# Vector-engine setup order: input layernorm and weight folding moved between the by-source and by-destination edge passes, with the matching store order on the sync queue

A Trainium2 kernel in raw Bass, reviewed for correctness before it was run.

## The reference

~~~python
import numpy as np
import jax
import jax.numpy as jnp
def _softmax(x, axis=-1):
    return jax.nn.softmax(x, axis=axis)
def _gelu(x):
    return jax.nn.gelu(x, approximate=True)
def _silu(x):
    return jax.nn.silu(x)
def _sigmoid(x):
    return jax.nn.sigmoid(x)
def _layernorm(x, axis=-1, eps=1e-05):
    m = jnp.mean(x, axis=axis, keepdims=True)
    v = jnp.var(x, axis=axis, keepdims=True)
    return (x - m) / jnp.sqrt(v + eps)
def _scatter_add(tgt, idx, src, axis=0):
    return tgt.at[idx].add(src)
def _segment_sum(src, seg, n):
    return jax.ops.segment_sum(src, seg, n)
kernel_name = 'mk_gnn_ffn_d1_gnn_r16_b48b6b'
def setup_inputs(seed: int=0):
    np.random.seed(seed)
    _w = jnp.asarray
    def _rec_inputs():
        import jax
        import jax.numpy as jnp
        _gk = jax.random.key(seed)
        x = -0.0003713 + 1 * jax.random.normal(jax.random.fold_in(_gk, 1), (3125, 256), jnp.float32)
        _s = jax.random.randint(jax.random.fold_in(_gk, 2), (25000,), 0, 3125, jnp.int32)
        _d = jax.random.randint(jax.random.fold_in(_gk, 3), (25000,), 0, 3125, jnp.int32)
        _loop = jnp.arange(3125, dtype=jnp.int32)
        src = jnp.concatenate([_s, _d, _loop])
        dst = jnp.concatenate([_d, _s, _loop])
        _o = jnp.argsort(dst, stable=True)
        src = src[_o]
        dst = dst[_o]
        edge_attr_256 = -2.25437e-05 + 0.999858 * jax.random.normal(jax.random.fold_in(_gk, 11), (53125, 256), jnp.float32)
        return (x, src, dst, edge_attr_256)
    x, src, dst, edge_attr_256 = _rec_inputs()
    def _L0_gnn_setup():
        import jax, jax.numpy as jnp
        import numpy as np
        N_NODES = 3125
        N_EDGES = 15625
        EMBED_DIM = 256
        LEAKY_SLOPE = 0.01
        LN_EPS = 1e-05
        def _calc_messages(H, E, idx, W, b):
            Hh = H[idx]
            raw = jnp.concatenate([Hh, E, Hh + E, Hh * E], axis=1)
            return raw @ W.T + b
        key = jax.random.key(seed)
        ks = jax.random.split(key, 6)
        d = EMBED_DIM
        H = jax.random.normal(ks[0], (N_NODES, d), dtype=jnp.float32)
        E = jax.random.normal(ks[1], (N_EDGES, d), dtype=jnp.float32)
        ht = jax.random.randint(ks[2], (N_EDGES, 2), 0, N_NODES, dtype=jnp.int32)
        scale = 1.0 / np.sqrt(4 * d)
        W_fwd = jax.random.normal(ks[3], (d, 4 * d), dtype=jnp.float32) * scale
        W_back = jax.random.normal(ks[4], (d, 4 * d), dtype=jnp.float32) * scale
        b_fwd = jnp.zeros((d,), dtype=jnp.float32)
        b_back = jnp.zeros((d,), dtype=jnp.float32)
        gamma = jnp.ones((d,), dtype=jnp.float32)
        beta = jnp.zeros((d,), dtype=jnp.float32)
        return {'H': H, 'E': E, 'ht': ht, 'W_fwd': W_fwd, 'b_fwd': b_fwd, 'W_back': W_back, 'b_back': b_back, 'gamma': gamma, 'beta': beta}
    _L0_gnn_all = _L0_gnn_setup()
    _L0_gnn_in = {k: v for k, v in _L0_gnn_all.items() if k in ('W_fwd', 'b_fwd', 'W_back', 'b_back', 'gamma', 'beta')}
    del _L0_gnn_all
    def _L0_ffn_setup():
        import jax, jax.numpy as jnp
        import numpy as np
        B, K, D = (512, 16, 256)
        E = 32
        H = int(D * 0.25)
        key = jax.random.key(seed)
        ks = jax.random.split(key, 7)
        d_rs = D ** (-0.5)
        h_rs = H ** (-0.5)
        x = jax.random.normal(ks[0], (B, K, D), dtype=jnp.float32)
        router_w = jax.random.uniform(ks[1], (E, D), jnp.float32, -d_rs, d_rs)
        router_b = jax.random.uniform(ks[2], (E,), jnp.float32, -d_rs, d_rs)
        W1 = jax.random.uniform(ks[3], (E, D, H), jnp.float32, -h_rs, h_rs)
        b1 = jax.random.uniform(ks[4], (E, H), jnp.float32, -h_rs, h_rs)
        W2 = jax.random.uniform(ks[5], (E, H, D), jnp.float32, -d_rs, d_rs)
        b2 = jax.random.uniform(ks[6], (E, D), jnp.float32, -d_rs, d_rs)
        return {'x': x, 'router_w': router_w, 'router_b': router_b, 'W1': W1, 'b1': b1, 'W2': W2, 'b2': b2}
    _L0_ffn_all = _L0_ffn_setup()
    _L0_ffn_in = {k: v for k, v in _L0_ffn_all.items() if k in ('router_w', 'router_b', 'W1', 'b1', 'W2', 'b2')}
    del _L0_ffn_all
    return {'x': x, 'src': src, 'dst': dst, 'edge_attr_256': edge_attr_256, 'L0_gnn_W_fwd': _L0_gnn_in['W_fwd'], 'L0_gnn_b_fwd': _L0_gnn_in['b_fwd'], 'L0_gnn_W_back': _L0_gnn_in['W_back'], 'L0_gnn_b_back': _L0_gnn_in['b_back'], 'L0_gnn_gamma': _L0_gnn_in['gamma'], 'L0_gnn_beta': _L0_gnn_in['beta'], 'L0_ffn_router_w': _L0_ffn_in['router_w'], 'L0_ffn_router_b': _L0_ffn_in['router_b'], 'L0_ffn_W1': _L0_ffn_in['W1'], 'L0_ffn_b1': _L0_ffn_in['b1'], 'L0_ffn_W2': _L0_ffn_in['W2'], 'L0_ffn_b2': _L0_ffn_in['b2']}
def reference(x, src, dst, edge_attr_256, L0_gnn_W_fwd, L0_gnn_b_fwd, L0_gnn_W_back, L0_gnn_b_back, L0_gnn_gamma, L0_gnn_beta, L0_ffn_router_w, L0_ffn_router_b, L0_ffn_W1, L0_ffn_b1, L0_ffn_W2, L0_ffn_b2):
    import jax
    import jax.numpy as jnp
    def _L0_gnn_ref(H, E, ht, W_fwd, b_fwd, W_back, b_back, gamma, beta):
        import jax, jax.numpy as jnp
        import numpy as np
        N_NODES = 3125
        N_EDGES = 15625
        EMBED_DIM = 256
        LEAKY_SLOPE = 0.01
        LN_EPS = 1e-05
        def _calc_messages(H, E, idx, W, b):
            Hh = H[idx]
            raw = jnp.concatenate([Hh, E, Hh + E, Hh * E], axis=1)
            return raw @ W.T + b
        n = H.shape[0]
        heads = ht[:, 0]
        tails = ht[:, 1]
        messages_fwd = _calc_messages(H, E, heads, W_fwd, b_fwd)
        messages_back = _calc_messages(H, E, tails, W_back, b_back)
        msg_dst = jnp.concatenate([tails, heads])
        messages = jnp.concatenate([messages_fwd, messages_back], axis=0)
        agg = jax.ops.segment_sum(messages, msg_dst, num_segments=n)
        cnt = jax.ops.segment_sum(jnp.ones((messages.shape[0],), dtype=messages.dtype), msg_dst, num_segments=n)
        agg = agg / jnp.maximum(cnt, 1.0)[:, None]
        x = jax.nn.leaky_relu(agg, LEAKY_SLOPE) + H
        mu = jnp.mean(x, axis=-1, keepdims=True)
        var = jnp.var(x, axis=-1, keepdims=True)
        out = (x - mu) * jax.lax.rsqrt(var + LN_EPS) * gamma + beta
        return out
    def _L0_ffn_ref(x, router_w, router_b, W1, b1, W2, b2):
        import jax, jax.numpy as jnp
        import numpy as np
        B, K, D = (512, 16, 256)
        E = 32
        H = int(D * 0.25)
        xf = x.reshape(-1, D)
        logits = xf @ router_w.T + router_b
        idx = jnp.argmax(logits, axis=-1)
        w1t = jnp.take(W1, idx, axis=0)
        h = jnp.einsum('nd,ndh->nh', xf, w1t) + jnp.take(b1, idx, axis=0)
        h = jax.nn.relu(h)
        w2t = jnp.take(W2, idx, axis=0)
        out = jnp.einsum('nh,nhd->nd', h, w2t) + jnp.take(b2, idx, axis=0)
        out = jax.nn.relu(out)
        return out.reshape(x.shape)
    edge_index_t = jnp.stack([src, dst], axis=1)
    x = x + _L0_gnn_ref(_layernorm(x, axis=-1), edge_attr_256, edge_index_t, L0_gnn_W_fwd, L0_gnn_b_fwd, L0_gnn_W_back, L0_gnn_b_back, L0_gnn_gamma, L0_gnn_beta)
    x = x + _L0_ffn_ref(_layernorm(x, axis=-1)[None], L0_ffn_router_w, L0_ffn_router_b, L0_ffn_W1, L0_ffn_b1, L0_ffn_W2, L0_ffn_b2)[0]
    return x
_drawn_inputs = setup_inputs
def setup_inputs(seed=0):
    import zlib
    import numpy as np
    out = dict(_drawn_inputs(seed))
    spreads = {'L0_gnn_b_fwd': (0.0, 0.376),
     'L0_gnn_b_back': (0.0, 0.339),
     'L0_gnn_gamma': (1.0, 0.2),
     'L0_gnn_beta': (0.0, 0.1)}
    factors = {'L0_ffn_b1': 8.0, 'L0_ffn_b2': 4.555}
    for name, (base, spread) in spreads.items():
        noise = np.random.default_rng([zlib.crc32(name.encode()), seed]).standard_normal(out[name].shape)
        drawn = base * np.exp(spread * noise) if base else spread * noise
        out[name] = jnp.asarray(drawn.astype(out[name].dtype))
    for name, factor in factors.items():
        out[name] = (out[name] * factor).astype(out[name].dtype)
    return out
~~~

## The kernel before

This version passed the check below.

Parts that the change does not touch are left out, as marked.

~~~python
import concourse.bass as bass
from concourse import mybir
from contextlib import ExitStack
F32, I32, U16, BF16 = mybir.dt.float32, mybir.dt.int32, mybir.dt.uint16, mybir.dt.bfloat16
ALU = mybir.AluOpType
ACT = mybir.ActivationFunctionType
AX = mybir.AxisListType
P = 128
N, D = 3125, 256
E = 53125
RP, RC = 125, 425
NBLK = (N + P - 1) // P
TAIL = N - (NBLK - 1) * P
UNROLL = 8
RING = 4
TILES = -(-((E + NBLK * (P - 1)) // P) // UNROLL) * UNROLL
GROUPS = TILES // UNROLL
SLOTS = P * TILES
SW = 3 * D + 1
SB = 2 * SW
NX, NH, SLOPE, EPS = 32, 64, 0.01, 1e-5
FT = (N + NX * (P - 1)) // P
ES = 4
W_AT = 2 * D
W_LEN = 2 * NH + D
B1_AT = W_AT + 2 * W_LEN
NONE = -1048576.0
FULL = E // P
XS = 2 * D + 6
DST, KEY, EDGE, SRC, SLOT, NDST = range(6)
SENT = D + 2
TO, FROM = 0, 1
def gnn_ffn(nc, x, src, dst, edge, w_fwd, b_fwd, w_back, b_back, gamma, beta,
# ... lines 34 to 36 left out
    with ctx:
        def sb(name, cols, dt=F32, rows=P):
            return ctx.enter_context(nc.sbuf_tensor(name, [rows, cols], dt))
        def sem(name):
            return ctx.enter_context(nc.semaphore(name))
        def dram(name, shape, dt=F32):
            return nc.dram_tensor(name, shape, dt, kind="Internal").ap()
        h_dram = dram("h_rows", (NBLK * P, D))
        to_dram = dram("to_table", (SLOTS + E, 6), I32)
        from_dram = dram("rows_by_src", (SLOTS, SENT))
# ... lines 47 to 50 left out
        def carve(cols, dt=F32):
# ... lines 52 to 57 left out
            return v if dt == F32 else v.bitcast(dt)
        x_sb = carve(NBLK * D)
        h_sb = carve(NBLK * D)
        keys = carve(2 * RC, I32)
        next_i = carve(RC, I32)
# ... lines 63 to 82 left out
        S = arena[:, :].rearrange("p (b w) -> p b w", b=NBLK)
        w_gnn = sb("w_gnn", 2 * 6 * D)
        rows = sb("rows", 940 + 3 * FT)
        X = sb("X", UNROLL * XS)
        PROH = sb("PROH", RING * (D + 1 + P))
        PR = PROH[:, 0:RING * (D + 1)]
        OH = PROH[:, RING * (D + 1):]
# ... lines 90 to 107 left out
        flag_i = sb("flag_i", 1, I32, 1)
        w_raw = X[:, 0:2 * 2 * 4 * D]
        Xv = X[:, :].rearrange("p (u w) -> p u w", u=UNROLL)
        Xi = X[:, :].bitcast(I32).rearrange("p (u w) -> p u w", u=UNROLL)
# ... lines 112 to 117 left out
        ST = X[:, 0:2 * 6 * P].rearrange("p (d k n) -> p d k n", d=2, k=6)
# ... lines 119 to 133 left out
        M = w_gnn[:, 0:NX * NBLK]
# ... lines 135 to 141 left out
        ps = [ctx.enter_context(nc.psum_tensor(f"ps{i}", [P, 1024], F32)) for i in range(4)]
        x_in, keys_in, next_in, w_in = sem("x_in"), sem("keys_in"), sem("next_in"), sem("w_in")
        const_ready = sem("const_ready")
        meta_id = sem("meta_id")
        v_step = sem("v_step")
        std_ready, var_ready = sem("std_ready"), sem("var_ready")
        h_ready, h_out = sem("h_ready"), sem("h_out")
        stats_done = sem("stats_done")
        init_out = sem("init_out")
        xs_init = sem("xs_init")
# ... lines 152 to 163 left out
        flag_ready = sem("flag_ready")
        wsum_ready, wt_ready, wt_read = sem("wsum_ready"), sem("wt_ready"), sem("wt_read")
        meta_in = [sem(f"meta_in{u}") for u in range(UNROLL)]
        late_done, key_dst_done, key_done = sem("late_done"), sem("key_dst_done"), sem("key_done")
# ... lines 168 to 194 left out
        tiles_known = sem("tiles_known")
        ones_row = sem("ones_row")
        y_in = [sem(f"y_in{s}") for s in range(4)]
        out_ready = sem("out_ready")
        out_done = [sem(f"out_done{s}") for s in range(4)]
        f_h_ps = [ps[s][:, 512:512 + NH] for s in range(ES)]
        f_hT_ps = [ps[s][0:NH, 512 + NH:512 + NH + P] for s in range(ES)]
        f_o_ps = [ps[s][:, 512 + NH + P:512 + NH + P + D] for s in range(ES)]
        tot_ps = [ps[d][:, 0:NBLK] for d in range(2)]
        base_ps = [ps[d][:, 512:512 + NBLK] for d in range(2)]
        dis_ps = ps[2][:, 512:513]
        DEPTH = 6
        def has(i, lag):
            return not isinstance(i, int) or 0 <= i - lag < NBLK
        block = ctx.enter_context(nc.Block())
        @block.sync
        def _(sp):
            for i, k in ((FROM, src), (TO, dst)):
                sp.dma_start(keys[0:RP, i * RC:(i + 1) * RC],
                             k.rearrange("(p c) -> p c", c=RC)).then_inc(keys_in, 16)
            sp.wait_ge(const_ready, 13)
            xs = x_sb.rearrange("p (b d) -> p b d", b=NBLK)
            sp.dma_start(xs[:, 0:NBLK - 1, :],
                         x[0:(NBLK - 1) * P, :].rearrange("(b p) d -> p b d", p=P)).then_inc(x_in, 16)
            sp.dma_start(xs[0:TAIL, NBLK - 1, :], x[(NBLK - 1) * P:N, :]).then_inc(x_in, 16)
            sp.wait_ge(meta_id, 3)
            sp.dma_start(to_dram[0:SLOTS, :].rearrange("(p t) f -> p (t f)", p=P), to_init).then_inc(init_out, 16)
            last = (RP - 1) * RC
            sp.dma_start(next_i[0:RP - 1, :], dst[1:last + 1].rearrange("(p c) -> p c", c=RC)).then_inc(next_in, 16)
            sp.dma_start(next_i[RP - 1:RP, 0:RC - 1],
                         dst[last + 1:E].rearrange("(a c) -> a c", a=1)).then_inc(next_in, 16)
            wr = w_raw.rearrange("p (d o i) -> p d o i", d=2, o=2)
            for i, w in ((TO, w_fwd), (FROM, w_back)):
                sp.dma_start(wr[:, i], w.rearrange("(o p) i -> p o i", p=P)).then_inc(w_in, 16)
            sp.dma_start(from_dram[FULL * P:SLOTS, :].rearrange("(a p) w -> p a w", p=P),
                         empty.rearrange("p (a w) -> p a w", a=1).broadcast_to([P, TILES - FULL, SENT])).then_inc(from_init, 16)
            sp.wait_ge(last_known, 1)
            with sp.Fori(0, NBLK) as b:
                row = nc.values_load(last_row_i[0:1, bass.ds(b, 1)], engines=[mybir.EngineType.SP], min_val=0,
                                     max_val=SLOTS - P, skip_runtime_bounds_check_because="clamped when computed")
                sp.wait_ge(from_init, 16 * b + 16)
                sp.dma_start(from_dram[bass.ds(row, P), :], empty).then_inc(from_init, 16)
            sp.wait_ge(meta_ready, 1)
            sp.dma_start(to_dram[SLOTS:SLOTS + E, :].rearrange("(p c) f -> p (c f)", p=RP),
                         meta[0:RP, :]).then_inc(linear_out, 16)
            sp.wait_ge(h_ready, 1)
            sp.dma_start(h_dram.rearrange("(b p) d -> p b d", p=P),
                         h_sb.rearrange("p (b d) -> p b d", b=NBLK)).then_inc(h_out, 16)
            for c in range(D // P):
                sp.dma_start(xs_dram[:, c * P:(c + 1) * P].rearrange("(a p) w -> p a w", p=P),
                             ones_m[:, :].rearrange("p (a w) -> p a w", a=1).broadcast_to([P, FT, P])).then_inc(xs_init, 16)
            sp.wait_ge(tables_done, 1)
            sp.wait_ge(wt_read, 6)
            sp.wait_ge(flag_ready, 1)
            sp.wait_ge(linear_out, 16)
            def load_tiles(k, with_edges):
                assert 2 * UNROLL == 16
                k16 = 16 * k if isinstance(k, int) else sp.snap(16 * k)
                for h in range(0, UNROLL, 4):
                    _, row = nc.values_load_multi_w_load_instructions(
                        tile_rows_i[0:1, bass.ds(k16 + 2 * h, 8)], engines=[mybir.EngineType.SP],
                        min_val=0, max_val=SLOTS + E - P,
                        skip_runtime_bounds_check_because="clamped to the tables when computed")
                    for u in range(h, h + 4):
                        sp.wait_ge(mm_done, k * UNROLL + u + 1)
                        if not isinstance(k, int):
                            sp.wait_ge(sent[u], k16)
                        sp.dma_start(Xi[:, u, 2 * D:], to_dram[bass.ds(row[2 * (u - h) + 1], P), :]).then_inc(meta_in[u], 16)
                        if with_edges:
                            e0 = nc.s_assert_within(row[2 * (u - h)], 0, E - P, skip_runtime_bounds_check_because="clamped "
                                                    "to the edges when computed")
                            sp.dma_start(Xv[:, u, D:2 * D], edge[bass.ds(e0, P), :]).then_inc(edges_in[u], 16)
            sorted_reg = nc.values_load(flag_i[0:1, 0:1], engines=[mybir.EngineType.SP], min_val=0, max_val=1,
                                        skip_runtime_bounds_check_because="a comparison's 0 or 1")
            with sp.If(sorted_reg == 1):
                load_tiles(0, True)
                with sp.Fori(1, GROUPS) as k:
                    load_tiles(k, True)
            with sp.If(sorted_reg == 0):
                load_tiles(0, False)
                with sp.Fori(1, GROUPS) as k:
                    load_tiles(k, False)
            for u in range(UNROLL):
                sp.wait_ge(sent[u], 16 * GROUPS)
            with sp.Fori(GROUPS, 2 * GROUPS) as k:
                for u in range(UNROLL):
                    sp.wait_ge(mm_done, k * UNROLL + u + 1)
                    sp.dma_start(Xv[:, u, D:2 * D + 2],
                                 from_dram[bass.ds((k - GROUPS) * (UNROLL * P) + u * P, P), :]).then_inc(meta_in[u], 16)
            sp.wait_ge(loop_done, 1)
# ... lines 285 to 303 left out
            def rows_of(b1_):
# ... lines 305 to 307 left out
                sp.wait_ge(staged, b1_)
                sp.dma_start(arena[:, bass.ds(b * SB + D, D)], h_dram[bass.ds(b * P, P), :]).then_inc(hx_in, 16)
                sp.dma_start(arena[0:n, bass.ds(b * SB + 2 * D, D)], x[bass.ds(b * P, n), :]).then_inc(hx_in, 16)
            with sp.Fori(1, NX // 2 + 5) as b1_:
# ... lines 312 to 328 left out
        def _(g):
            g.memset(x_sb.rearrange("p (b d) -> p b d", b=NBLK)[:, NBLK - 1, :], 0.0).then_inc(const_ready, 1)
            g.memset(next_i, 1 << 24).then_inc(const_ready, 1)
            g.iota(iota_f[:, :], pattern=[[1, P]], base=0, channel_multiplier=0,
# ... lines 333 to 362 left out
            with g.If(sorted_reg == 0):
                for c in range(RC):
                    g.indirect_dma_start(
                        out=to_dram[:, :], out_offset=bass.IndirectOffsetOnAxis(ap=slot_id[0:RP, c:c + 1], axis=0),
                        in_=mt[0:RP, c, :], in_offset=None).then_inc(to_out, 16)
                g.wait_ge(to_out, 16 * RC)
            g.wait_ge(h_out, 16)
            g.wait_ge(from_init, 16 * (NBLK + 1))
            g.nop().then_inc(tables_done, 1)
            g.wait_ge(wt_read, 6)
            def gather(u, word, table_rows, at_, signal):
                g.indirect_dma_start(out=Xv[:, u, at_:at_ + D], out_offset=None, in_=table_rows[:, :],
                                     in_offset=bass.IndirectOffsetOnAxis(
                                         ap=Xi[:, u, 2 * D + word:2 * D + word + 1], axis=0)).then_inc(signal, 16)
            def send(u, loads):
# ... lines 378 to 380 left out
                g.indirect_dma_start(out=from_dram[:, :], out_offset=bass.IndirectOffsetOnAxis(
                    ap=slot_to[:, u:u + 1], axis=0),
                    in_=Xv[:, u, D:D + SENT], in_offset=None, bounds_check=SLOTS - 1, oob_is_err=False).then_inc(sent[u], 16)
            def first_pass(gather_edges):
                with g.Fori(16, 16 * GROUPS + 1, 16) as loads:
                    for u in range(UNROLL):
                        g.wait_ge(const_ready, 15)
                        g.wait_ge(meta_in[u], loads)
                        if gather_edges:
                            gather(u, EDGE, edge, D, edges_in[u])
                        gather(u, SRC, h_dram, 0, got[u])
                        if u >= 3:
                            send(u - 3, loads)
# ... lines 394 to 399 left out
            with g.Fori(16 * (GROUPS + 1), 16 * 2 * GROUPS + 1, 16) as loads:
                for u in range(UNROLL):
                    g.wait_ge(const_ready, 15)
                    g.wait_ge(meta_in[u], loads)
                    gather(u, DST, h_dram, 0, got[u])
            g.wait_ge(rows_in, 16 * 6)
            g.nop().then_inc(xb_ready, 1)
            with g.Fori(1, NBLK + 1) as b1_:
                b = b1_ - 1
# ... lines 409 to 413 left out
            for b in range(NBLK):
                n = P if b < NBLK - 1 else TAIL
                g.indirect_dma_start(
                    out=xs_dram[:, :], out_offset=bass.IndirectOffsetOnAxis(ap=slot_xi[0:n, b:b + 1], axis=0),
                    in_=S[0:n, b, D:2 * D], in_offset=None).then_inc(xs_out, 16)
            for s in range(ES):
                g.wait_ge(ys_out[s], 16 * (FT // ES))
            for b in range(NBLK):
# ... lines 422 to 424 left out
                g.indirect_dma_start(
                    out=yg[0:n, b % 4, :], out_offset=None, in_=ys_dram[:, :],
                    in_offset=bass.IndirectOffsetOnAxis(ap=slot_xi[0:n, b:b + 1], axis=0)).then_inc(y_in[b % 4], 16)
        @block.scalar
        def _(a):
            a.nop().then_inc(st_copied[0], 1)
            a.nop().then_inc(xT_copied, 1)
            a.wait_ge(var_ready, 1)
            a.activation(sm(1, NBLK), sm(0, NBLK), ACT.Sqrt).then_inc(std_ready, 1)
            for i in range(6):
                a.wait_ge(wt_ready, i + 1)
# ... lines 436 to 508 left out
                    a.dma_start(ys_dram[bass.ds((ES * k + s) * P, P), :], y2[:, s, :]).then_inc(ys_out[s], 16)
            rows_back(0)
            hidden(0)
            with a.Fori(1, FT // ES) as k:
                rows_back(k)
                hidden(k)
                store(k - 1)
            store(FT // ES - 1)
        @block.vector
        def _(v):
            steps = [0]
            def done(ins):
                steps[0] += 1
                ins.then_inc(v_step, 1)
                v.wait_ge(v_step, steps[0])
            v.nop().then_inc(summed, RING)
            for d in range(2):
                v.nop().then_inc(pick_done[d], 1)
            v.nop().then_inc(st_copied[1], 1)
            v.nop().then_inc(agg_read, 1)
            v.nop().then_inc(picked, 1)
            v.nop().then_inc(f_oc, ES)
            done(v.memset(eps_c, EPS))
            v.wait_ge(const_ready, 15)
            mt = meta.rearrange("p (c f) -> p c f", f=6)
            tile_f, tend, off = sm(7), sm(14), sm(15)
            cnt = sm(4)
            def edge_slots(d, done):
                po = pos[0:RP, :]
                done(v.memset(po, 0.0))
                with v.Fori(1, NBLK + 1) as b1_:
                    b = b1_ - 1
                    mem = member[0:RP, bass.ds(b * RC, RC)]
                    rk = rank[0:RP, 0:RC]
                    v.wait_ge(pick_done[d], b1_)
                    v.tensor_tensor_scan(rk, ones_r[0:RP, :], mem, off[0:RP, bass.ds(b + d * NBLK, 1)],
                                         ALU.mult, ALU.add).then_inc(scan_done[d], 1)
                    v.wait_ge(scan_done[d], b1_)
                    v.tensor_tensor(rk, rk, mem, ALU.mult).then_inc(masked[d], 1)
                    v.wait_ge(masked[d], b1_)
                    v.tensor_tensor(po, po, rk, ALU.add).then_inc(pick_done[d], 1)
                v.wait_ge(pick_done[d], NBLK + 1)
            for d in (FROM, TO):
                kd, bi = (t[0:RP, d * RC:(d + 1) * RC] for t in (keys, blk_i))
                bh = blk_h[0:RP, d * (RC + 1):d * (RC + 1) + RC]
                v.wait_ge(keys_in, 32)
                done(v.tensor_scalar(bi, kd, 7, None, ALU.logical_shift_right))
                done(v.tensor_copy(bh, bi))
                with v.Fori(0, NBLK) as b:
                    v.tensor_scalar(member[0:RP, bass.ds(b * RC, RC)], bh,
                                    iota_f[0:RP, bass.ds(b, 1)], 0.0, ALU.is_equal, ALU.add,
                                    accum_out=cnt[0:RP, bass.ds(b + d * NBLK, 1)]).then_inc(cmp_done[d], 1)
                v.wait_ge(cmp_done[d], NBLK)
                if d == FROM:
                    done(v.tensor_scalar(low_i[0:RP, :], kd, P - 1, None, ALU.bitwise_and))
                    done(v.tensor_scalar(mt[0:RP, :, KEY].bitcast(F32), low_i[0:RP, :], -1.0, None, ALU.mult))
                    done(v.tensor_copy(mt[0:RP, :, SRC], kd))
                else:
                    done(v.tensor_scalar(mt[0:RP, :, NDST].bitcast(F32), kd, -1.0, None, ALU.mult))
                    done(v.tensor_copy(mt[0:RP, :, DST], kd))
                    v.nop().then_inc(meta_ready, 1)
                c25 = slice(d * NBLK, (d + 1) * NBLK)
                v.wait_ge(base_ready[d], 1)
                done(v.tensor_scalar(sm(5, dt=I32)[:, c25], tot_ps[d], float(P - 1), None, ALU.add))
                done(v.tensor_scalar(sm(6, dt=I32)[:, c25], sm(5, dt=I32)[:, c25], 7, None, ALU.logical_shift_right))
                done(v.tensor_copy(tile_f[:, c25], sm(6, dt=I32)[:, c25]))
                done(v.tensor_tensor_scan(tend[:, c25], ones_m[:, 0:NBLK], tile_f[:, c25], 0.0, ALU.mult, ALU.add))
                done(v.tensor_tensor(tile_f[:, c25], tend[:, c25], tile_f[:, c25], ALU.subtract))
                done(v.tensor_scalar(tile_f[:, c25], tile_f[:, c25], float(P), -1.0, ALU.mult, ALU.add))
                done(v.tensor_tensor(off[0:RP, c25], base_ps[d][0:RP, :], tile_f[0:RP, c25], ALU.add))
                if d == FROM:
                    done(v.tensor_scalar(sm(8, NBLK), tend[:, c25], float(P), -float(P), ALU.mult, ALU.add))
                    done(v.tensor_scalar(sm(8, NBLK), sm(8, NBLK), 0.0, None, ALU.max))
                    v.tensor_copy(last_row_i[:, :], sm(8, NBLK)[0:1, :]).then_inc(last_known, 1)
                if d == FROM:
                    edge_slots(d, done)
                    done(v.tensor_copy(mt[0:RP, :, SLOT], pos[0:RP, :]))
            v.wait_ge(next_in, 32)
            nx = next_i[0:RP, :]
            done(v.tensor_scalar(row_i[0:RP, :], nx, 7, None, ALU.logical_shift_right))
            done(v.tensor_tensor(rank[0:RP, 0:RC], row_i[0:RP, :], blk_i[0:RP, TO * RC:(TO + 1) * RC], ALU.is_lt))
            v.tensor_reduce(sorted_f[0:RP, 0:1], rank[0:RP, 0:RC], AX.X, ALU.add).then_inc(disorder_ready, 1)
            v.wait_ge(disorder_sum, 1)
            done(v.tensor_scalar(sorted_f[:, 1:2], dis_ps, 0.0, None, ALU.is_equal))
            in_order = sorted_f[:, 1:2]
            done(v.tensor_copy(flag_i[0:1, :], in_order[0:1, :]))
            sorted_reg = nc.values_load(flag_i[0:1, 0:1], engines=[mybir.EngineType.DVE], min_val=0, max_val=1,
                                        skip_runtime_bounds_check_because="a comparison's 0 or 1")
            with v.If(sorted_reg == 0):
                u_steps = [0]
                def u_done(ins):
                    u_steps[0] += 1
                    ins.then_inc(u_step, 1)
                    v.wait_ge(u_step, u_steps[0])
                edge_slots(TO, u_done)
                u_done(v.tensor_copy(slot_id[0:RP, :], pos[0:RP, :]))
            v.nop().then_inc(slots_ready, 1)
            tbv = tile_b.rearrange("p (d t) -> p t d", d=2)
            done(v.memset(tile_b, 0.0))
            done(v.memset(delta_t, 0.0))
            done(v.tensor_tensor_scan(sm(8, NBLK), ones_m[:, 0:NBLK], tot_ps[TO], 0.0, ALU.mult, ALU.add))
            done(v.tensor_tensor(sm(8, NBLK), sm(8, NBLK), tot_ps[TO], ALU.subtract))
            done(v.tensor_tensor(sm(8, NBLK), sm(8, NBLK), tile_f[:, TO * NBLK:(TO + 1) * NBLK], ALU.subtract))
            done(v.tensor_tensor(sm(9, NBLK - 1), sm(8, NBLK)[:, 1:NBLK], sm(8, NBLK)[:, 0:NBLK - 1], ALU.subtract))
            v.nop().then_inc(tb_done, 1)
            v.nop().then_inc(td_done, 1)
            with v.Fori(1, NBLK) as b1_:
                b = b1_ - 1
                v.wait_ge(tb_done, b1_)
                v.scalar_tensor_tensor(tbv[:, :, FROM], tile_n, tend[:, bass.ds(b + FROM * NBLK, 1)],
                                       tbv[:, :, FROM], ALU.is_ge, ALU.add)
                v.scalar_tensor_tensor(tbv[:, :, TO], tile_n, tend[:, bass.ds(b + TO * NBLK, 1)],
                                       tbv[:, :, TO], ALU.is_ge, ALU.add).then_inc(tb_done, 1)
                v.wait_ge(td_done, b1_)
                v.tensor_scalar(step_t, tile_n, tend[:, bass.ds(b + TO * NBLK, 1)], sm(9, NBLK - 1)[:, bass.ds(b, 1)],
                                ALU.is_ge, ALU.mult).then_inc(te_done, 1)
                v.wait_ge(te_done, b1_)
                v.tensor_tensor(delta_t, delta_t, step_t, ALU.add).then_inc(td_done, 1)
            v.wait_ge(tb_done, NBLK)
            v.wait_ge(td_done, NBLK)
            done(v.tensor_copy(tile_blk_i[:, :], tile_b[0:1, :]))
            done(v.tensor_scalar(first_n[:, :], tbv[:, :, TO], float(P), None, ALU.mult))
            done(v.tensor_scalar(step_t, tile_n, float(P), -1.0, ALU.mult, ALU.add))
            done(v.tensor_scalar(delta_t, delta_t, sm(8, NBLK)[:, 0:1], None, ALU.add))
            done(v.tensor_tensor(delta_t, delta_t, step_t, ALU.add))
            done(v.tensor_scalar(first_e[:, :], delta_t, in_order, None, ALU.mult))
            rf = rows_f.rearrange("p (t f) -> p t f", f=2)
            done(v.tensor_scalar(rf[:, :, 0], delta_t, float(E - P), None, ALU.min))
            done(v.tensor_scalar(step_t, tile_n, float(P), None, ALU.mult))
            done(v.tensor_tensor(delta_t, rf[:, :, 0], step_t, ALU.subtract))
            done(v.tensor_scalar(delta_t, delta_t, float(SLOTS), in_order, ALU.add, ALU.mult))
            done(v.tensor_tensor(rf[:, :, 1], delta_t, step_t, ALU.add))
            done(v.tensor_copy(tile_rows_i[:, :], rows_f[0:1, :]))
            v.nop().then_inc(flag_ready, 1)
            v.wait_ge(x_in, 32)
            xs = x_sb.rearrange("p (b d) -> p b d", b=NBLK)
            hs = h_sb.rearrange("p (b d) -> p b d", b=NBLK)
            st6 = sm(10, 6 * NBLK)
            mv = sm(13, 2 * NBLK)
            for b in range(NBLK):
                v.bn_stats(st6[:, 6 * b:6 * b + 6], xs[:, b, :]).then_inc(stats_done, 1)
            v.wait_ge(stats_done, NBLK)
            for b in range(NBLK):
                v.bn_aggr(mv[:, 2 * b:2 * b + 2], st6[:, 6 * b:6 * b + 6]).then_inc(stats_done, 1)
            v.wait_ge(stats_done, 2 * NBLK)
            mv2 = mv.rearrange("p (b t) -> p b t", t=2)
            v.tensor_scalar(sm(0, NBLK), mv2[:, :, 1], EPS, None, ALU.add).then_inc(var_ready, 1)
            v.wait_ge(std_ready, 1)
            done(v.reciprocal(sm(0, NBLK), sm(1, NBLK)))
            for b in range(NBLK):
                v.tensor_scalar(hs[:, b, :], xs[:, b, :], mv2[:, b, 0:1], sm(0, NBLK)[:, b:b + 1],
                                ALU.subtract, ALU.mult).then_inc(stats_done, 1)
            v.wait_ge(stats_done, 3 * NBLK)
            v.nop().then_inc(h_ready, 1)
            v.wait_ge(w_in, 32)
            wr = w_raw.rearrange("p (d o i) -> p (d o) i", d=2, o=2)
            for part in range(2):
                w = wr[:, :, part * D:(part + 1) * D]
                v.tensor_tensor(w, w, wr[:, :, 2 * D:3 * D], ALU.add).then_inc(wsum_ready, 1)
            v.wait_ge(h_out, 16)
            v.wait_ge(init_out, 16)
            v.wait_ge(from_init, 16 * (NBLK + 1))
            done(v.memset(arena[:, 0:SCATTERED], 0.0))
            v.wait_ge(tables_done, 1)
            v.wait_ge(linear_out, 16)
            done(v.memset(arena[:, SCATTERED:], 0.0))
            AHEAD = 2
            def product(d, k, u):
                if u >= UNROLL:
                    k, u = k + 1, u - UNROLL
                n = k * UNROLL + u
                if d == TO and u % 2 == 0:
                    pair = k * (UNROLL // 2) + u // 2
                    v.wait_ge(key_done, n + 2)
                    v.scalar_tensor_tensor(outside[:, :], key_blk[:, u:u + 2], P - 0.5, key_blk[:, u:u + 2],
                                           ALU.add, ALU.mult).then_inc(outside_done, 1)
                    v.wait_ge(outside_done, pair + 1)
                    v.tensor_scalar(away[:, :], outside[:, :], 0.0, float(1 << 20), ALU.is_gt,
                                    ALU.mult).then_inc(away_done, 1)
                    v.wait_ge(away_done, pair + 1)
                    v.tensor_tensor(slot_to[:, u:u + 2], away[:, :], Xi[:, u:u + 2, 2 * D + SLOT],
                                    ALU.add).then_inc(slot_known[u // 2], 16)
                v.wait_ge(mm_done, n + UNROLL - RING + 1)
                v.wait_ge(got[u], 16 * k + 16)
                if d == TO:
                    v.wait_ge(edges_in[u], 16 * k + 16)
                v.tensor_tensor(PRv[:, u % RING, 0:D], Xv[:, u, 0:D], Xv[:, u, D:2 * D],
                                ALU.mult).then_inc(prod_ready, 1)
            def sums_of(d, k, last):
                _, blocks = nc.values_load_multi_w_load_instructions(
                    tile_blk_i[0:1, bass.ds(k * UNROLL, UNROLL)], engines=[mybir.EngineType.DVE],
                    min_val=0, max_val=NBLK - 1,
                    skip_runtime_bounds_check_because="a count of at most NBLK - 1 comparisons that hold")
                for u in range(UNROLL):
                    if not last or u + AHEAD < UNROLL:
                        product(d, k, u + AHEAD)
                    sums = arena[:, bass.ds(blocks[u] * SB + d * SW, SW)]
                    n = k * UNROLL + u
                    v.wait_ge(mm_done, n + UNROLL + 1)
                    v.wait_ge(summed, n + RING)
                    v.tensor_tensor(sums, sums, ps[u % RING][:, 0:SW], ALU.add).then_inc(summed, 1)
# ... lines 710 to 715 left out
            v.wait_ge(summed, 2 * TILES + RING)
            v.nop().then_inc(loop_done, 1)
            v.wait_ge(rows_in, 16 * 6)
            v.wait_ge(rwT_ready, 1)
            done(v.tensor_copy(rwT, ps[3][:, 512:512 + 2 * NX]))
            v.nop().then_inc(rwT_copied, 1)
            rinv = sm(1, NBLK)
            done(v.tensor_tensor(rinv, S[:, :, SW - 1], S[:, :, 2 * SW - 1], ALU.add))
            done(v.tensor_scalar(rinv, rinv, 1.0, None, ALU.max))
            done(v.reciprocal(rinv, rinv))
            def col(t, c, n=1):
                return t[:, bass.ds(c, n)]
            def turn(i):
# ... lines 729 to 750 left out
                if has(i, 3):
                    b = i - 3
                    b1_ = b + 1 if isinstance(b, int) else v.snap(b + 1)
                    v.wait_ge(x1_std, b1_)
                    v.reciprocal(sm(17, 1), sm(2, 1)).then_inc(x1_rstd, 1)
                    v.wait_ge(x1_rstd, b1_)
                    v.tensor_scalar(col(arena, b * SB + D, D), col(arena, b * SB, D), sm(12, 1), sm(17, 1),
                                    ALU.subtract, ALU.mult).then_inc(block_done, 1)
                if has(i, 2):
                    b = i - 2
                    b1_ = b + 1 if isinstance(b, int) else v.snap(b + 1)
                    x1 = col(arena, b * SB, D)
                    v.wait_ge(r_std, b1_)
                    v.reciprocal(sm(16, 1), sm(0, 1)).then_inc(r_rstd, 1)
                    v.scalar_tensor_tensor(x1, x1, sm(13, 1), ga_r, ALU.subtract, ALU.mult).then_inc(scaled, 1)
                    v.wait_ge(r_rstd, b1_)
                    v.wait_ge(scaled, b1_)
# ... lines 768 to 770 left out
                    v.wait_ge(x1_done, b1_)
                    v.bn_stats(sm(11, 6), x1).then_inc(x1_sum, 1)
                    v.wait_ge(const_ready, 15)
                    v.wait_ge(x1_sum, b1_)
                    v.bn_aggr(sm(12, 2), sm(11, 6)).then_inc(x1_stat, 1)
                if has(i, 1):
                    b = i - 1
# ... lines 778 to 790 left out
                    v.wait_ge(msg_done[3], b1_)
                    v.bn_stats(sm(10, 6), r).then_inc(r_sum, 1)
                    v.wait_ge(const_ready, 15)
                    v.wait_ge(r_sum, b1_)
                    v.bn_aggr(sm(13, 2), sm(10, 6)).then_inc(r_stat, 1)
            for i in range(DEPTH):
                turn(i)
# ... lines 798 to 806 left out
            done(v.tensor_reduce(valid, ident[:, 0:TAIL], AX.X, ALU.add))
            done(v.tensor_scalar(Mv[:, :, NBLK - 1], Mv[:, :, NBLK - 1], valid, None, ALU.mult))
            v.nop().then_inc(onehot_ready, 1)
            v.wait_ge(ranks_ready, 1)
            rk_ps, ct_ps = ps[0][:, 0:NX * NBLK], ps[1][:, 0:NX * NBLK]
# ... lines 812 to 819 left out
            done(v.tensor_reduce(ex_c, R1.rearrange("p (e b) -> p e b", e=NX), AX.X, ALU.add))
            done(v.tensor_scalar(ex_i, ex_c, float(P - 1), None, ALU.add))
            done(v.tensor_scalar(ex_s.bitcast(I32), ex_i, 7, None, ALU.logical_shift_right))
            done(v.tensor_copy(ex_t, ex_s.bitcast(I32)))
            done(v.tensor_tensor_scan(ex_e, ones_m[:, 0:NX], ex_t, 0.0, ALU.mult, ALU.add))
            done(v.tensor_tensor(ex_t, ex_e, ex_t, ALU.subtract))
            done(v.tensor_tensor_scan(ex_s, ones_m[:, 0:NX], ex_c, 0.0, ALU.mult, ALU.add))
            done(v.tensor_tensor(ex_s, ex_s, ex_c, ALU.subtract))
            done(v.scalar_tensor_tensor(ex_p, ex_t, float(P), ex_s, ALU.mult, ALU.subtract))
            done(v.tensor_tensor(R2, R2, R1, ALU.subtract))
            for i in range(2):
                part = R2[:, i * half:(i + 1) * half]
                done(v.tensor_tensor(part, part, rk_ps[i], ALU.add))
            R2v = R2.rearrange("p (e b) -> p e b", e=NX)
            done(v.tensor_tensor(R2v, R2v, ex_p.rearrange("p (e a) -> p e a", a=1).broadcast_to([P, NX, NBLK]), ALU.add))
            done(v.tensor_tensor(R2, R2, M, ALU.mult))
            done(v.tensor_reduce(slot_x, R2.rearrange("p (e b) -> p b e", e=NX), AX.X, ALU.add))
            done(v.tensor_copy(slot_xi, slot_x))
            v.nop().then_inc(slots_x_ready, 1)
            tv = R3.rearrange("p (t e) -> p t e", e=NX - 1)
            done(v.tensor_tensor(tv, iota_f[0:1, 0:FT].rearrange("p (t a) -> p t a", a=1).broadcast_to([1, FT, NX - 1]),
# ... lines 841 to 845 left out
            done(v.tensor_copy(ti[:, 0, :], te))
            done(v.tensor_scalar(ti[:, 1, :], ti[:, 0, :], 1, None, ALU.logical_shift_right))
            done(v.tensor_scalar(ti[:, 2, :], ti[:, 0, :], 1, None, ALU.bitwise_and))
            done(v.tensor_scalar(te, ti[:, 1, :], float(SB), None, ALU.mult))
            tp = ti.rearrange("p f t -> p (f t)")[:, 0:2 * FT].rearrange("p (t f) -> p t f", f=2)
            ww = tile_e.rearrange("p (f t) -> p f t", f=2)[:, 1, :]
# ... lines 852 to 854 left out
            done(v.tensor_copy(tp[:, :, 1], te))
            v.nop().then_inc(tiles_known, 1)
            done(v.memset(hT2[NH:NH + 1, :, :], 1.0))
            v.nop().then_inc(ones_row, 1)
            def expert_tiles(k):
                for s in range(ES):
                    v.wait_ge(f_hT, ES * k + s + 1)
                    v.tensor_copy(hT2[0:NH, s, :], f_hT_ps[s]).then_inc(f_hTc, 1)
                for s in range(ES):
                    v.wait_ge(f_o, ES * k + s + 1)
                    if not isinstance(k, int):
                        v.wait_ge(ys_out[s], 16 * k)
                    v.tensor_scalar(y2[:, s, :], f_o_ps[s], 0.0, None, ALU.max).then_inc(f_oc, 1)
            expert_tiles(0)
            with v.Fori(1, FT // ES) as k:
# ... lines 870 to 876 left out
        def _(pe):
            pe.nop().then_inc(mm_done, UNROLL)
            pe.nop().then_inc(sT_ready[0], 1)
            pe.nop().then_inc(sT_ready[1], 1)
            pe.nop().then_inc(logits_ready, 1)
            pe.nop().then_inc(xT_ready, 1)
            pe.nop().then_inc(f_xT, ES)
            cnt = sm(4)
            pe.wait_ge(const_ready, 15)
# ... lines 886 to 891 left out
            nc.tensor.matmul(dis_ps, ones_m[0:RP, :], sorted_f[0:RP, 0:1], start=True, stop=True).then_inc(disorder_sum, 1)
            pe.wait_ge(wsum_ready, 2)
            pe.wait_ge(flag_ready, 1)
            ws = w_raw.rearrange("p (d o i) -> p d o i", d=2, o=2)
            for i in range(6):
                if i >= 3:
# ... lines 898 to 1019 left out
_INS = ['x', 'src', 'dst', 'edge_attr_256', 'L0_gnn_W_fwd', 'L0_gnn_b_fwd', 'L0_gnn_W_back', 'L0_gnn_b_back',
        'L0_gnn_gamma', 'L0_gnn_beta', 'L0_ffn_router_w', 'L0_ffn_router_b', 'L0_ffn_W1', 'L0_ffn_b1',
        'L0_ffn_W2', 'L0_ffn_b2']
def kernel(**inputs):
# ... lines 1024 to 1029 left out
    for name in _INS:
        a = _np.ascontiguousarray(inputs[name])
        arrays[f"in_{name}_dram"] = a
        args.append(nc.dram_tensor(f"in_{name}_dram", a.shape, _mybir.dt.from_np(a.dtype), kind="ExternalInput").ap())
    out = nc.dram_tensor("out_0_dram", (N, D), _mybir.dt.float32, kind="ExternalOutput").ap()
# ... lines 1035 to 1038 left out
~~~

## The change

The change starts the layernorm of x, the store of its rows to `h_dram`, and the folding of the message weights earlier. The vector work moves into `normalise_and_sum_weights()`, called once after the FROM half of the edge sort and before the TO half. On the sync queue the `h_dram` store moves ahead of the `meta` store, because `h_ready` now rises before `meta_ready`. The store of the normalised rows then overlaps the TO half of the sort instead of following the whole setup.

~~~diff
--- before.py
+++ after.py
@@ -233,14 +233,14 @@
                 row = nc.values_load(last_row_i[0:1, bass.ds(b, 1)], engines=[mybir.EngineType.SP], min_val=0,
                                      max_val=SLOTS - P, skip_runtime_bounds_check_because="clamped when computed")
                 sp.wait_ge(from_init, 16 * b + 16)
                 sp.dma_start(from_dram[bass.ds(row, P), :], empty).then_inc(from_init, 16)
+            sp.wait_ge(h_ready, 1)
+            sp.dma_start(h_dram.rearrange("(b p) d -> p b d", p=P),
+                         h_sb.rearrange("p (b d) -> p b d", b=NBLK)).then_inc(h_out, 16)
             sp.wait_ge(meta_ready, 1)
             sp.dma_start(to_dram[SLOTS:SLOTS + E, :].rearrange("(p c) f -> p (c f)", p=RP),
                          meta[0:RP, :]).then_inc(linear_out, 16)
-            sp.wait_ge(h_ready, 1)
-            sp.dma_start(h_dram.rearrange("(b p) d -> p b d", p=P),
-                         h_sb.rearrange("p (b d) -> p b d", b=NBLK)).then_inc(h_out, 16)
             for c in range(D // P):
                 sp.dma_start(xs_dram[:, c * P:(c + 1) * P].rearrange("(a p) w -> p a w", p=P),
                              ones_m[:, :].rearrange("p (a w) -> p a w", a=1).broadcast_to([P, FT, P])).then_inc(xs_init, 16)
             sp.wait_ge(tables_done, 1)
@@ -547,8 +547,34 @@
                     v.tensor_tensor(rk, rk, mem, ALU.mult).then_inc(masked[d], 1)
                     v.wait_ge(masked[d], b1_)
                     v.tensor_tensor(po, po, rk, ALU.add).then_inc(pick_done[d], 1)
                 v.wait_ge(pick_done[d], NBLK + 1)
+            def normalise_and_sum_weights():
+                v.wait_ge(x_in, 32)
+                xs = x_sb.rearrange("p (b d) -> p b d", b=NBLK)
+                hs = h_sb.rearrange("p (b d) -> p b d", b=NBLK)
+                st6 = sm(10, 6 * NBLK)
+                mv = sm(13, 2 * NBLK)
+                for b in range(NBLK):
+                    v.bn_stats(st6[:, 6 * b:6 * b + 6], xs[:, b, :]).then_inc(stats_done, 1)
+                v.wait_ge(stats_done, NBLK)
+                for b in range(NBLK):
+                    v.bn_aggr(mv[:, 2 * b:2 * b + 2], st6[:, 6 * b:6 * b + 6]).then_inc(stats_done, 1)
+                v.wait_ge(stats_done, 2 * NBLK)
+                mv2 = mv.rearrange("p (b t) -> p b t", t=2)
+                v.tensor_scalar(sm(0, NBLK), mv2[:, :, 1], EPS, None, ALU.add).then_inc(var_ready, 1)
+                v.wait_ge(std_ready, 1)
+                done(v.reciprocal(sm(0, NBLK), sm(1, NBLK)))
+                for b in range(NBLK):
+                    v.tensor_scalar(hs[:, b, :], xs[:, b, :], mv2[:, b, 0:1], sm(0, NBLK)[:, b:b + 1],
+                                    ALU.subtract, ALU.mult).then_inc(stats_done, 1)
+                v.wait_ge(stats_done, 3 * NBLK)
+                v.nop().then_inc(h_ready, 1)
+                v.wait_ge(w_in, 32)
+                wr = w_raw.rearrange("p (d o i) -> p (d o) i", d=2, o=2)
+                for part in range(2):
+                    w = wr[:, :, part * D:(part + 1) * D]
+                    v.tensor_tensor(w, w, wr[:, :, 2 * D:3 * D], ALU.add).then_inc(wsum_ready, 1)
             for d in (FROM, TO):
                 kd, bi = (t[0:RP, d * RC:(d + 1) * RC] for t in (keys, blk_i))
                 bh = blk_h[0:RP, d * (RC + 1):d * (RC + 1) + RC]
                 v.wait_ge(keys_in, 32)
@@ -582,8 +608,9 @@
                     v.tensor_copy(last_row_i[:, :], sm(8, NBLK)[0:1, :]).then_inc(last_known, 1)
                 if d == FROM:
                     edge_slots(d, done)
                     done(v.tensor_copy(mt[0:RP, :, SLOT], pos[0:RP, :]))
+                    normalise_and_sum_weights()
             v.wait_ge(next_in, 32)
             nx = next_i[0:RP, :]
             done(v.tensor_scalar(row_i[0:RP, :], nx, 7, None, ALU.logical_shift_right))
             done(v.tensor_tensor(rank[0:RP, 0:RC], row_i[0:RP, :], blk_i[0:RP, TO * RC:(TO + 1) * RC], ALU.is_lt))
@@ -639,33 +666,8 @@
             done(v.tensor_scalar(delta_t, delta_t, float(SLOTS), in_order, ALU.add, ALU.mult))
             done(v.tensor_tensor(rf[:, :, 1], delta_t, step_t, ALU.add))
             done(v.tensor_copy(tile_rows_i[:, :], rows_f[0:1, :]))
             v.nop().then_inc(flag_ready, 1)
-            v.wait_ge(x_in, 32)
-            xs = x_sb.rearrange("p (b d) -> p b d", b=NBLK)
-            hs = h_sb.rearrange("p (b d) -> p b d", b=NBLK)
-            st6 = sm(10, 6 * NBLK)
-            mv = sm(13, 2 * NBLK)
-            for b in range(NBLK):
-                v.bn_stats(st6[:, 6 * b:6 * b + 6], xs[:, b, :]).then_inc(stats_done, 1)
-            v.wait_ge(stats_done, NBLK)
-            for b in range(NBLK):
-                v.bn_aggr(mv[:, 2 * b:2 * b + 2], st6[:, 6 * b:6 * b + 6]).then_inc(stats_done, 1)
-            v.wait_ge(stats_done, 2 * NBLK)
-            mv2 = mv.rearrange("p (b t) -> p b t", t=2)
-            v.tensor_scalar(sm(0, NBLK), mv2[:, :, 1], EPS, None, ALU.add).then_inc(var_ready, 1)
-            v.wait_ge(std_ready, 1)
-            done(v.reciprocal(sm(0, NBLK), sm(1, NBLK)))
-            for b in range(NBLK):
-                v.tensor_scalar(hs[:, b, :], xs[:, b, :], mv2[:, b, 0:1], sm(0, NBLK)[:, b:b + 1],
-                                ALU.subtract, ALU.mult).then_inc(stats_done, 1)
-            v.wait_ge(stats_done, 3 * NBLK)
-            v.nop().then_inc(h_ready, 1)
-            v.wait_ge(w_in, 32)
-            wr = w_raw.rearrange("p (d o i) -> p (d o) i", d=2, o=2)
-            for part in range(2):
-                w = wr[:, :, part * D:(part + 1) * D]
-                v.tensor_tensor(w, w, wr[:, :, 2 * D:3 * D], ALU.add).then_inc(wsum_ready, 1)
             v.wait_ge(h_out, 16)
             v.wait_ge(init_out, 16)
             v.wait_ge(from_init, 16 * (NBLK + 1))
             done(v.memset(arena[:, 0:SCATTERED], 0.0))
~~~

## The check

The check is the build for the chip, then a run in the instruction-level simulator with its race detector on. The run must end, and the outputs must be finite and agree with the reference within bounds. The ways it can end:

A. it passes
B. a data race: two accesses to the same memory (SBUF, PSUM or DRAM) that nothing orders, a PSUM bank conflict among them
C. a semaphore race: a wait that different increments can meet, or an increment or clear that is not ordered with a wait and can change what the wait sees
D. deadlock or hang: instructions wait on each other for ever, whether the build finds the cycle, the simulator stops, or the run times out
E. NaN or inf turns up in an output or on the way
F. wrong values: finite, but they differ from the reference by more than the check allows
G. a read of memory that was never written or still holds another tile's data, or an access out of bounds
H. the build refuses the kernel: no space, an operand or instruction that the hardware rules do not allow, or a check of the builder such as low-precision accumulation
I. the chip stops the program with an error

## The review, before the run

The instructions are the same as before. The risks are therefore the order, what must stay live across the new position, and any wait that used to imply another.

**Deadlock.** The moved code waits on `x_in` 32, `std_ready` 1 and `w_in` 32.
- SP issues both x loads after `const_ready` 13, and DVE has already passed `const_ready` 15.
- SP issues the two weight loads after `meta_id` 3 and before `last_known`, so no later DVE step gates them by program order. No visible DVE line raises `meta_id`, and gpsimd appears to raise it early. Its lines are not shown.
- ACT does only two nops before `a.wait_ge(var_ready, 1)`.
- SP then waits for `last_known` (raised in FROM), `h_ready` (raised after FROM), and `meta_ready` (raised in TO). That matches DVE's new order. With SP's old order, `h_ready` before `meta_ready` would merely have delayed the store.

**Counts.** `stats_done` reaches 25, 50 and 75, and the waits ask for the same values. `h_ready`, `wsum_ready` and `var_ready` keep their totals because the helper is called once, under `if d == FROM`. `done` is the outer closure, and its Python counter follows emission order outside any loop or branch.

**Small columns.** This is the main liveness question. `tend[:, FROM]` must now survive normalisation, because the later tile loop reads `tend[:, bass.ds(b + FROM * NBLK, 1)]`. Previously its last use came first.
- `tend` is slot 14 and `off` is slot 15, each used over 50 columns. The old kernel wrote TO's `off` and read FROM's `tend` afterwards, so the slot stride must be at least 50.
- `st6 = sm(10, 6 * NBLK)` is 150 columns, which is slots 10 to 12. `mv` is 50 columns, slot 13.
- Neither reaches slot 14. Slots 0 and 1 are apart from 4 to 9.
- FROM's `cnt`, `off` and `tile_f` are not needed by DVE after `edge_slots(FROM)`.

**h_sb and x_sb.** The `h_dram` DMA now reads `h_sb` while DVE runs the TO pass, so no TO scratch may share that region. `x_sb`, `h_sb`, `keys` and `next_i` come from successive `carve` calls. A rough sum of the scratch at four bytes per element is near 37,500 columns, against 25 × 1538 = 38,450 in the arena, so no overlay is needed. The rest of the carve list is not shown, so this place deserves the least trust. The arena memset still waits on `h_out`.

**w_raw.** It is 4096 columns of `X`. The weight loads already landed there unordered with the TO pass, so no TO scratch can live there. The fold is in place, waits on `w_in`, and its two parts write disjoint columns. SP refills `X` only after `wt_read` 6.

**Implied order.** `wsum_ready` no longer implies that the TO work is finished. PE has `pe.wait_ge(flag_ready, 1)` after `wsum_ready`, so its transposes cannot overwrite PSUM while DVE still reads `tot_ps[TO]` or `dis_ps`. ACT inherits that order through `wt_ready`. `h_out` no longer implies `flag_ready` either, but SP waits explicitly on `flag_ready` and `linear_out` before reading `tile_rows_i` and `to_dram`. DVE waits on `tables_done` and `linear_out` before clearing the scattered part of the arena.

**PSUM.** The moved code touches none. TO's base matmul still needs TO's comparisons, which come later.

**Same-engine hazards.** The slot copy before the helper is waited through `done`. Inside, each dependent stage waits on `stats_done`, `std_ready` or `v_step`. The next write to `bi` and `member` follows the `pick_done` wait of `edge_slots`.

**Shapes, numerics, uninitialised reads.** All are unchanged. The padded rows of the last x block are zeroed before the load, under `const_ready`.

Chances: A 91%, B 3%, C 1%, D 2%, E 0.5%, F 1.5%, G 0.5%, H 0.4%, I 0.1%.

Forecast: A

## The result

The version passed the check.

## Which parts matter

Each of these was run through the same check:

- the change without its part at lines 237 to 237 (from `sp.wait_ge(meta_ready, 1)`) of the kernel before: deadlocked ("DeadlockException: Deadlock detected! / simulate(): machine quiescent with 5 timeline(s) still parked — deadlock: /   core 0 I-2210: parked on SemWait { wait: SyncWait { sync_type: semaphore, id: 110, ant_name: Some("h_out"), wait_mode: sem_ge_imm, wait_value: Some(16), wait_reg: None }, receive_overhead_ns: 8 }")
- the change without its part at lines 643 to 667 (from `v.wait_ge(x_in, 32)`) of the kernel before: failed with a data race ("RaceCondition: Single-core race (core 0) / READ(small) without proper synchronization with prior op WRITE(small) which is DVE instruction #353, but this READ is only synchronized with DVE instructions through #352. / Prior Instruction I-3565 : DVE BNStats wait:S[x_in]>=32 out=[dt.float32@small_set+500:[[901, 128], [1, 6]]] in=[dt.float32@arena_set:[[38450, 128], [1, 256]]]  update:S[stats_done]++1")

## Why

The move holds for three reasons: each half of it occurs exactly once, the columns that must survive normalisation lie outside the ones it writes, and the order that used to be implied is also stated by explicit waits.

**One store.** `h_out` has one producer, the `h_dram` store on the sync queue. Two waits need it: `v.wait_ge(h_out, 16)` and `g.wait_ge(h_out, 16)`. With the inserted store left out and the old one still deleted, the run deadlocked with a timeline parked on `h_out` at 16. In code order, sync passes the `from_dram` loop, stores `meta`, and comes to `sp.wait_ge(tables_done, 1)`. Gpsimd raises `tables_done` only after its own `h_out` wait, and no instruction is left to raise `h_out`. The tool text does not name the parked engine. This run shows that the store must exist. It does not show that its new place is needed.

**One normalisation.** The waits on `stats_done` are absolute: 25, 50 and 75. With the old block kept as well, the helper has already brought the count to 75. The second `v.wait_ge(stats_done, NBLK)` then passes at once, and its `bn_aggr` can read `st6` before the second `bn_stats` has written it. The tool named a BNStats over arena columns 0 to 255 (block 0) whose write a later read did not wait for, which fits this account. The second wait on `std_ready` would also have passed at once, and the printed scalar code takes its square root after `var_ready` only once.

**Small columns.** The same message puts `st6` at `small_set+500`, and `st6` is `sm(10, 6 * NBLK)`. Fifty columns per slot follows if the slots are evenly spaced from column 0; the body of `sm` is not printed, but the row width of 901 in the message fits 18 such slots. `st6` then covers 500 to 649, `mv` 650 to 699 and `tend` 700 to 749. The FROM half of `tend` now has to live through normalisation, because the tile loop reads `tend[:, bass.ds(b + FROM * NBLK, 1)]` afterwards. Had `mv` been one slot higher, it would have overwritten those columns and the by-source tile numbers would be wrong. The old order would have tolerated that layout (not run).

**Implied order.** `wsum_ready` used to follow `flag_ready` on the vector engine, and now precedes the whole TO pass. `pe.wait_ge(flag_ready, 1)` after `pe.wait_ge(wsum_ready, 2)` restores the order. Without it, the weight transposes could start while the vector engine still reads `tot_ps[TO]`, if they use the same banks; their targets are not printed (not run). Sync likewise waits on `flag_ready` and `linear_out` by name before it loads tiles.

**No cycle.** The helper needs `x_in`, `w_in` and `std_ready`. Sync issues the x and weight loads before it waits on `last_known`, and the scalar engine does only nops before `var_ready`. By reading, either order of the `h_ready` and `meta_ready` waits on sync should end, since the vector engine raises both before it waits on `h_out` (not run).

**h_sb during the TO pass.** The store can now read `h_sb` while TO runs. The pass with the race detector on closes this for the executed path. The inputs sort `dst`, so `flag_i` is 1 and the `sorted_reg == 0` branch, with `edge_slots(TO, u_done)`, does not run. That `pos` and `slot_id` stay clear of `h_sb` there rests on their declarations, which are not printed. No timing is shown either.

## On a chip

The check exercises only the ordered-`dst` branch, so the unordered one stays open, which rests on the code. The Trainium skill's DMA page says that only the full 16 means the data has landed. The store of `h_dram` meets that with its own semaphore and a wait for 16, but nothing shown measures whether the earlier store saves time on a chip.

## The review in hindsight

The forecast was right. Two steps decided it. One was the counts: `stats_done` reaches 25, 50 and 75, and the other semaphores keep their totals "because the helper is called once"; the run with the old block kept shows what a second copy does. The other was the liveness of `tend` across slots 10 to 13. The review inferred a stride of at least 50 from the old kernel's use of `off` and `tend`. That use does force 50, because FROM's `tend` is the upper half of slot 14 and TO's `off` is the lower half of slot 15. What also forces 50 is that `st6`, 150 columns from slot 10, is live together with `mv` at slot 13, and the tool's `small_set+500` agrees with 50 exactly.

One gap: the review treated the TO pass as a single body when it asked whether scratch shares `h_sb`. The reference sorts `dst`, so `edge_slots(TO, u_done)` sits under a branch the check does not take. A clash between `pos` and `h_sb` there could not have shown in this check. The review's column sum argues against such a clash, but the branch should have been named.

## What to carry to other kernels

When a block with absolute semaphore targets moves, check that it and each store it feeds occur exactly once. A leftover copy passes its waits on the old counts and can race, and a lost producer leaves its waiters parked. List what must now stay live across the new position and compare column ranges with numbers. For each semaphore that rises earlier, look for an explicit wait that replaces the order it used to imply.
